# A change to a kernel

A Trainium2 kernel in raw Bass. Each change is traced through the code before it is run; then its result is given, and at the end why.

## The inputs

From the reference program:

~~~python
kernel_name = 'mk_gnn_resnorm_d2_gnn_r8_3ee653'
~~~

The reference program's inputs, by name, type and shape:

~~~text
x: float32 [6250, 64]
src: int32 [200000]
dst: int32 [200000]
edge_type_32: int32 [200000]
edge_weight: float32 [200000]
L0_gnn_weight: float32 [4, 64, 64]
L0_gnn_w_comp: float32 [32, 4]
L0_gnn_bias: float32 [64]
L1_gnn_W: float32 [64, 64]
L1_gnn_b: float32 [64]
~~~

## The kernel

This version passes the check below. Parts that the changes do not touch are left out, as marked.

~~~python
import concourse.bass as bass
from concourse import mybir
from contextlib import ExitStack
N = 6250
E = 200000
D = 64
R = 32
B = 4
P = 128
CH = 8
U = 3
WIN = 44
# ... lines 13 to 19 left out
TURNS = -(-BLOCKS // TURN)
STEPS = (ITERS + 1) * U
TILES = -(-N // P)
WB = 107
NPAD = TILES * P + max(WIN, WB)
BATCH_TILES = (7, 7, 7, 7, 7, 6, 4, 4)
BATCHES = len(BATCH_TILES)
BATCH = max(BATCH_TILES)
FIRST_TILE = [sum(BATCH_TILES[:b]) for b in range(BATCHES + 1)]
HALF = B // 2
EXTRA = -(-N // WIN)
DENSE = U * CH
QUAD = 4
QUADS = CH // QUAD
QUARTERS = U * QUADS
DENSE_CHUNKS = ITERS * DENSE
SPREAD = 7
LANE = P // QUAD
LEAST = 91
BLK = TILES * WB
KEYS = TILES * SPREAD
REACH = SPREAD - 1
OWN = SPREAD - 2
OVER = 4
DENSE_OF = [range(s * CH, s * CH + CH) for s in range(U)]
PAIRS = DENSE // 2
NODES_OF = [OWN] * (DENSE - 1) + [SPREAD]
LAST_BANK = (DENSE - 1) % 4
ROUND = 12582912.0
TURNED_AT = (11, 20, 29, 39, 48, 56, 61)
FIRST_APPLIED = TURNED_AT[0]
FIRST_REGULAR = 5
FIRST_STEPS = FIRST_REGULAR * U
TWO_HOTS = (5, 8, 12)
FIRST_KEYS_AT = (2, 4, 10)
LATER_KEYS_AT = (12, 21, 30, 40, 49)
KEY_PIECES = [(0, 1), (1, 4), (5, 10)] + [(15 + 10 * m, 10) for m in range(5)]
# ... lines 57 to 63 stand in the diff
FREED_BY = [min(b for b in range(BATCHES) if FIRST_TILE[b + 1] * P >= (v + 1) * SLOT) for v in range(EARLY_SLOTS)]
BANKS = 4
FETCHES = 4
MIXED_UNTIL = FIRST_REGULAR
FETCH_UNTIL = TURNED_AT[1] + 2
FETCHED = [i for i in range(FETCHES, FETCH_UNTIL) if i % FETCHES == FETCHES - 1]
FETCHED_ROWS = (24, 40, 32, 32)
REGISTERS = 16
NEAR = 4
KEPT = 8
GATHERED_BEHIND = {2: 5, 4: 8, 6: 9}
KEPT_FROM = ITERS * U - 5
def batches_done(b):
    return sum(at <= b for at in TURNED_AT)
def tiles_done(b):
    return FIRST_TILE[batches_done(b)]
def first_hots():
    found, unit = {}, 0
    for step in range(2, FIRST_STEPS):
        found[step] = list(range(unit, unit + (2 if step in TWO_HOTS else 1)))
        unit = found[step][-1] + 1
    assert unit == FIRST_STEPS + 1
    return found
def apart(blocks):
    return [blocks[n] for m in range(0, len(blocks), 4) for n in (m + 1, m + 3, m, m + 2) if n < len(blocks)]
LATE = (3, 6, 12, 15, 18, 27)
NORMS_OF_Y = ((0, 1), (2, 3), (4, 5), (6,), (7,))
def plan_visits():
    steps, waiting = {}, []
    for i in range(ITERS):
        last = max([e for e in QUOTA if TURNED_AT[e] + 2 <= i], default=0)
        if last and i == TURNED_AT[last] + 2:
            seen = 0 if last == 1 else OPEN[last - 1]
            of_entered = [(b, k, k + 1, k == batches_done(b) > 0) for b in apart(range(seen, OPEN[last])) for k in range(batches_done(b), last + 1)]
            of_seen = [(b, last, last + 1, False) for b in apart(range(seen))]
            waiting = of_entered + waiting + of_seen if last >= AHEAD_FROM else waiting + of_seen + of_entered
        for s in range(U):
            n = QUOTA[last][s] if last else 0
# ... lines 102 to 105 left out
    for b in apart(range(TURNED_AT[-1])) + apart(range(TURNED_AT[-1], ITERS)):
# ... lines 107 to 114 left out
    at = {unit[0]: unit for unit in high}
    return steps, late, low + of_two + [at[b] for b in (OPEN[-2] + 1, OPEN[-2], *apart(range(OPEN[-2] + 2, TURNED_AT[-1])), *apart(range(TURNED_AT[-1], ITERS)))]
VISITS, LEFT_OVER, REST = plan_visits()
UNITS = [unit for step in range(ITERS * U) for unit in VISITS[step]] + LEFT_OVER + REST
BEGUN = [sum(len(VISITS[m]) for m in range(n)) for n in range(ITERS * U + 1)]
REST_AT = len(UNITS) - len(REST)
LATE_AT = BEGUN[-1]
UNIT_WORDS = [(FIRST_TILE[end] - FIRST_TILE[k] + bool(with_partial)) * WB for _, k, end, with_partial in UNITS]
# ... lines 123 to 135 left out
COMPLETES = [max(n for n, (b, _, _, _) in enumerate(REST) if b < at) for at in TURNED_AT]
# ... lines 137 to 149 left out
assert len(TURNED_AT) == BATCHES - 1 and sum(n for _, n in KEY_PIECES) == ITERS
assert (B * SPREAD) <= LANE and TAIL <= QUAD and N - 1 + WB <= NPAD
LAST = N - (TILES - 1) * P
def gnn_two_layers(nc, x, src, dst, etype, eweight, w0, w_comp, bias0, w1, bias1, out):
# ... lines 154 to 163 left out
    partial_table = nc.dram_tensor("partial_table", (ITERS * P, WB), f32, kind="Internal").ap()
# ... lines 165 to 168 left out
    with ctx:
# ... lines 170 to 282 left out
        partials = sb("partials", [P, 2, WB])
# ... lines 284 to 292 left out
        def tile_of(u, t):
            return slots[slot_of[u]][:, t * WB:(t + 1) * WB]
# ... lines 295 to 303 left out
        def partial_of(u):
            return slots[slot_of[u]][:, UNIT_WORDS[u] - WB:UNIT_WORDS[u]]
        slot_of, used_last, loads_of, loads_until, free_at = [], [], [0] * len(slots), [], {}
        for u, (b, k, end, with_partial) in enumerate(UNITS):
            if u < BEGUN[-1]:
                step = next(n for n in range(ITERS * U) if BEGUN[n + 1] > u)
                opened = max(e for e in QUOTA if TURNED_AT[e] + 2 <= step // U)
                v = u % sum(freed_by <= opened for freed_by in FREED_BY)
            else:
                v = (EARLY_SLOTS + u - BEGUN[-1]) % SLOTS
            assert UNIT_WORDS[u] <= (SLOT if v < EARLY_SLOTS else LATE_SLOT)
            slot_of.append(v)
            used_last.append(free_at.get(v))
            free_at[v] = u
            loads_of[v] += 32 if with_partial else 16
            loads_until.append(loads_of[v])
        step_of_unit = [step for step in range(ITERS * U) for _ in VISITS[step]]
        loads_at, loads_begun = {step: [] for step in range(ITERS * U)}, 0
        for u in range(BEGUN[-1]):
            freed = (TURNED_AT[FREED_BY[slot_of[u]]] + 1) * U + 1 if used_last[u] is None else step_of_unit[used_last[u]]
            loads_begun = max(loads_begun, freed + 1, step_of_unit[u] - 2, UNITS[u][0] * U + 3 * U)
            assert loads_begun <= step_of_unit[u]
            loads_at[loads_begun].append(u)
        TOGETHER = BATCH * max(len(of) for of in NORMS_OF_Y)
        stats = sb("stats", [P, TOGETHER, 6])
        mean = sb("mean", [P, TOGETHER])
        half_diff = sb("half_diff", [P, TOGETHER])
        var_eps = sb("var_eps", [P, TOGETHER])
        std = sb("std", [P, TOGETHER])
        rstd = sb("rstd", [P, TOGETHER])
        neg_mean_rstd = sb("neg_mean_rstd", [P, TOGETHER])
        inv_deg = sb("inv_deg", [P, TILES])
        deg_scratch = sb("deg_scratch", [P, TILES])
        types_ps = pb("types_ps", [P, 512])
        coefs_ps = pb("coefs_ps", [P, 512])
        turn_ps = [types_ps, coefs_ps]
        partial_ps = coefs_ps[:, 64:64 + WB]
        dve_ps = pb("dve_ps", [P, 512])
        type_of_row = dve_ps[:, 0:1]
        win_iota = dve_ps[:, R:R + WIN]
        key_words = dve_ps[:, R + WIN:R + WIN + KEYS]
        key_iota = key_words.bitcast(f16).rearrange("p (v t) -> p v t", t=2)
        coef_w = dve_ps[:, 420:420 + CH * B].rearrange("p (c b) -> p c b", b=B)
        w_now_words = dve_ps[:, 460:460 + 3 * DENSE // 2].bitcast(i32)
        w_now = dve_ps[:, 460:460 + 3 * DENSE // 2].bitcast(bf16).rearrange("p (w j) -> p w j", w=3)
        key_now = dve_ps[:, 496:496 + QUADS]
# ... lines 350 to 359 stand in the diff
        y_ps = [window_ps, parts_ps]
        x_loaded = sem("x_loaded")
        params_loaded = sem("params_loaded")
        dst_loaded = sem("dst_loaded")
        consts_ready = sem("consts_ready")
        pool_step = sem("pool_step")
        params_zeroed = sem("params_zeroed")
        diag_ready = sem("diag_ready")
        bases_spread = sem("bases_spread")
        passes_ready = sem("passes_ready")
        start_step = sem("start_step")
        bases_read = sem("bases_read")
        base_ready = sem("base_ready")
        base_again = sem("base_again")
        rows_loaded = {a: sem(f"rows_loaded{a}") for a in (SRC, DST, WEIGHT)}
        rows_are_float = {a: sem(f"rows_are_float{a}") for a in (SRC, DST)}
        types_loaded = [sem(f"types_loaded{r}") for r in range(2)]
        type_step = sem("type_step")
        wc_step = sem("wc_step")
        wc_ready = sem("wc_ready")
        sources_ready = sem("sources_ready")
        first_rows_loaded = sem("first_rows_loaded")
        weights_ready = sem("weights_ready")
        acc_zeroed = sem("acc_zeroed")
        rows_turned = sem("rows_turned")
        edges_ready = sem("edges_ready")
        idx_ready = sem("idx_ready")
        gathers_begun = sem("gathers_begun")
        gathers_paced = sem("gathers_paced")
        counts_reset = sem("counts_reset")
        passes_begun = sem("passes_begun")
        rows_gathered = [sem(f"rows_gathered{s}") for s in range(U)]
        rows_listed = sem("rows_listed")
        bytes_listed = sem("bytes_listed")
        rows_fetched = [sem(f"rows_fetched{r}") for r in range(2)]
        types_hot = sem("types_hot")
        coefs_ready = sem("coefs_ready")
# ... lines 397 to 400 left out
        window_added = sem("window_added")
# ... lines 402 to 457 left out
        unit_read = sem("unit_read")
        unit_added = sem("unit_added")
# ... lines 460 to 475 left out
        FREE = 2 * U + 1
# ... lines 477 to 483 left out
        ALL_SUMMED = STEPS + FREE
# ... lines 485 to 487 left out
        START_BANKS = [dense_ps[0][:, :], node_ps[:, :], parts_ps[:, :], window_ps[:, 400:512]]
        def slot_is_free(step):
            return step + FREE - (U - 1)
# ... lines 491 to 496 left out
        def turned_before(h):
            return sum(at < h for at in TURNED_AT)
# ... lines 499 to 524 left out
        def load_unit(queue, u):
            b, k, end, with_partial = UNITS[u]
            v = slot_of[u]
            if used_last[u] is not None:
                queue.wait_ge(unit_read, used_last[u] + 1)
            elif v < EARLY_SLOTS:
                queue.wait_ge(x1_normed, FREED_BY[v] + 1)
            elif v < EARLY_SLOTS + n_room_slots:
                held = ITERS - 2
                queue.wait_ge(block_applied, held + 1)
                queue.wait_ge(blocks_stored[held % 2], 16 * (held // 2 + 1) + 16)
            else:
                queue.wait_ge(dense_summed, ALL_HOTS)
            queue.wait_ge(blocks_stored[b % 2], 16 * (b // 2 + 1) + 16)
            queue.dma_start(slots[v][:, 0:(FIRST_TILE[end] - FIRST_TILE[k]) * WB],
                         block_table[b * P:(b + 1) * P, FIRST_TILE[k] * WB:FIRST_TILE[end] * WB]).then_inc(unit_loaded[v], 16)
            if with_partial:
                queue.wait_ge(partials_stored[b % 2], 16 * (b // 2 + 1))
                queue.dma_start(partial_of(u), partial_table[b * P:(b + 1) * P, :]).then_inc(unit_loaded[v], 16)
        @block.sync
        def _(sp):
# ... lines 546 to 577 left out
            def fetch_rows(i):
# ... lines 579 to 582 left out
                if v == 0 and n:
                    sp.wait_ge(rows_read, FETCHED[n - 1] * U + U + FREE)
                first = sum(FETCHED_ROWS[:v])
                for r in range(first, first + FETCHED_ROWS[v], REGISTERS):
                    end = min(r + REGISTERS, first + FETCHED_ROWS[v])
                    _, found = nc.values_load_multi_w_load_instructions(
                        listed_rows[n:n + 1, r:end], engines=[mybir.EngineType.SP], min_val=0, max_val=(N - 1) * D * 4,
                        skip_runtime_bounds_check_because="sources are rows of x, as the reference takes them")
                    for p, at in zip(range(r, end), found):
                        sp.dma_start(fetched_rows[p:p + 1, :].bitcast(u8), x_bytes[:, bass.ds(at, D * 4)]).then_inc(rows_fetched[n % 2], 16)
            x_bytes = x.rearrange("(a n) f -> a (n f)", a=1).bitcast(u8)
            whole_types = etype[0:ITERS * U * CH * P].rearrange("(i q c e) -> i q c e", q=QUARTERS, c=4, e=P)
            last_types = etype[ITERS * U * CH * P:CHUNKS * P].rearrange("(c e) -> c e", e=P)
            def load_types(k, i, r):
                sp.wait_ge(types_hot, (k * (ITERS + 1) + i) * U + 1)
                for c in range(4):
                    rows = whole_types[bass.ds(i, 1), :, c, :].rearrange("i q e -> (i q) e").unsqueeze(0).to_broadcast([R, QUARTERS, P])
                    sp.dma_start(type_rows[R * c:R * c + R, r, :, :], rows).then_inc(types_loaded[r], 16)
            def load_last_types(k, r):
                sp.wait_ge(types_hot, (k * (ITERS + 1) + ITERS) * U + 1)
                for c in range(TAIL):
                    sp.dma_start(type_rows[R * c:R * c + R, r, 0, :], last_types[c:c + 1, :].to_broadcast([R, P])).then_inc(types_loaded[r], 16)
                sp.sem_inc(types_loaded[r], TYPE_LOADS - 16 * TAIL)
            def store_block(b, h):
                done = tiles_done(h)
                sp.wait_ge(chunk_copied, b * DENSE + DENSE + FREE_BANKS)
                sp.dma_start(block_table[bass.ds(b * P, P), done * WB:BLK],
                             blocks_out[:, h % 2, done:TILES, :].rearrange("p h w -> p (h w)")).then_inc(blocks_stored[h % 2], 16)
            def store_partial(b, h):
                sp.wait_ge(partial_taken, b + 1)
                sp.dma_start(partial_table[bass.ds(b * P, P), :], partials[:, h % 2, :]).then_inc(partials_stored[h % 2], 16)
            with sp.If(early == 1):
                list_rows()
                for i in range(2):
                    load_types(0, i, i)
                sp.wait_ge(bytes_listed, 1)
                for i in range(FIRST_REGULAR):
                    load_types(0, i + 2, i % 2)
# ... lines 621 to 626 stand in the diff
                        load_last_types(0, i % 2)
                    fetch_rows(i)
                    if tiles_done(i - 1):
                        store_partial(i - 1, i - 1)
                    if i == ITERS - 1:
                        for u in range(LATE_AT, LATE_AT + n_room_slots):
                            load_unit(sp, u)
                    store_block(i, i)
                for u in range(LATE_AT + n_room_slots, LATE_AT + SLOTS):
                    load_unit(sp, u)
                store_partial(ITERS - 1, ITERS - 1)
                for u in range(LATE_AT + SLOTS, len(UNITS)):
                    load_unit(sp, u)
            with sp.If(early == 0):
                with sp.Fori(0, passes) as k:
                    for i in range(2):
                        load_types(k, i, i)
                    with sp.Fori(0, ITERS // 2 - 1) as m:
                        for r in range(2):
                            load_types(k, m * 2 + (r + 2), r)
                    load_types(k, ITERS - 1, 0)
                    load_last_types(k, 1)
                sp.sem_inc(room_free, 1)
            sp.wait_ge(y_normed, BATCHES)
            sp.dma_start(out[FIRST_TILE[-2] * P:(TILES - 1) * P, :].rearrange("(t p) f -> p t f", p=P),
                         h_nodes[:, FIRST_TILE[-2]:TILES - 1, :]).then_inc(y_stored, 16)
            for p0, p1 in even(LAST):
                sp.dma_start(out[(TILES - 1) * P + p0:(TILES - 1) * P + p1, :], h_nodes[p0:p1, TILES - 1, :]).then_inc(y_stored, 16)
            sp.wait_ge(y_stored, 16 * (BATCHES + 2))
        @block.gpsimd
        def _(pool):
            nc.gpsimd.memset(ones[:, 0:P], 1.0).then_inc(pool_step, 1)
            nc.gpsimd.memset(ident[:, :], 0.0).then_inc(pool_step, 1)
            pool.wait_ge(pool_step, 2)
            nc.gpsimd.affine_select(out=ident[:, :], in_=ident[:, :], compare_op=ALU.not_equal, fill=1.0, base=0,
                                    pattern=[[-1, P]], channel_multiplier=1).then_inc(consts_ready, 1)
# ... lines 663 to 710 left out
            def reset_counts(kk):
                pool.wait_ge(group_summed, kk * STEPS + FREE)
# ... lines 713 to 762 left out
        def _(act):
# ... lines 764 to 805 left out
            for n, (bank, (i0, i1)) in enumerate(zip(START_BANKS, START_ITERS)):
                act.wait_ge(starts_spread, n + 1 if n < len(START_ITERS) - 1 else n + 2)
                nc.scalar.copy(starts[:, i0:i1, :], bank[:, 0:(i1 - i0) * DENSE].rearrange("p (i j) -> p i j", j=DENSE))
            nc.scalar.copy(tail_starts[:, :], window_ps[:, 508:508 + TAIL]).then_inc(starts_copied, 1)
# ... lines 810 to 818 left out
            def copy_part(step, q, count):
                act.wait_ge(rows_read, step + 1 + FREE)
                act.wait_ge(group_summed, step - 1 + FREE)
# ... lines 822 to 837 left out
            def copy_self(b, part, bank):
# ... lines 839 to 841 left out
                nc.scalar.copy(acc1[0:D, (FIRST_TILE[b] + t0) * P:(FIRST_TILE[b] + t1) * P],
                               bank[0:D, 0:(t1 - t0) * P]).then_inc(self_added, 1)
# ... lines 844 to 853 left out
            def begin_block(b, u, h):
# ... lines 855 to 858 left out
                nc.scalar.copy(blocks_out[:, h % 2, :, LEAST:WB], zero[:, 0:1].unsqueeze(2).to_broadcast([P, TILES, WB - LEAST])).then_inc(tail_zeroed, 1)
            def offsets_of(b, s):
                _, found = nc.values_load_multi_w_load_instructions(
                    offsets[0:1, b, DENSE_OF[s].start:DENSE_OF[s].stop], engines=[mybir.EngineType.Activation], min_val=0, max_val=WB - SPREAD,
                    skip_runtime_bounds_check_because="take_starts limits every offset to 0 to WB - SPREAD")
# ... lines 864 to 868 left out
                act.wait_ge(dense_summed, n + 1 + FREE_HOTS)
                act.wait_ge(chunk_copied, n + FREE_BANKS)
                nodes = max(NODES_OF[j], REACH)
                nc.scalar.copy(blocks_out[:, h % 2, :, bass.ds(offset, nodes)],
                               dense_ps[j % 4][:, 0:nodes * TILES].rearrange("p (w h) -> p h w", h=TILES)).then_inc(chunk_copied, 1)
            def copy_unit(b, h, s):
                for j, offset in zip(DENSE_OF[s], offsets_of(b, s)):
                    copy_chunk(b, h, j, offset)
            with act.If(early == 1):
                def index(step):
                    if step < ITERS * U:
                        index_group(rows_read, step, step, step % U, CH, 1)
                    else:
                        index_group(rows_read, step, step, 0, TAIL, U)
                for step in range(2, FIRST_STEPS):
                    copy_part(step - 2, step % 2, 1)
                    index(step + 1)
                    if step >= U:
                        for unit in first_hots()[step - 1]:
                            b, s = divmod(unit, U)
                            if s == 0:
                                begin_block(b, b // 2, b)
                            copy_unit(b, b, s)
                for i in range(FIRST_REGULAR, ITERS):
                    turned = TURNED_AT.index(i - 1) if i - 1 in TURNED_AT else None
                    for s in range(U):
                        if s == 0:
                            begin_block(i, i // 2, i)
                        if turned is not None and s == 1:
                            act.wait_ge(norm_ready, turned + 1)
                        if turned is not None and s == 2:
                            clear_upper(turned)
                        for j, offset in zip(DENSE_OF[s], offsets_of(i, s)):
                            copy_chunk(i, i, j, offset)
                            v = j - DENSE_OF[s].start
                            if turned is not None and s == 2 and v == 0:
                                copy_self(turned, 0, parts_ps)
# ... lines 906 to 913 stand in the diff
                                    last.then_inc(x1_normed, 1)
                        if turned is not None and s == 1:
                            store_x1(turned)
                        if turned is not None and s == 2:
                            copy_self(turned, 1, parts_ps)
                    if i in TURNED_AT:
                        take_root(0, TURNED_AT.index(i))
                copy_part(ITERS * U - 2, 1, 1)
                copy_part(ITERS * U - 1, 0, 1)
                copy_part(ITERS * U, 1, U)
                take_root(0, BATCHES - 1)
                store_x1(BATCHES - 1)
                clear_upper(BATCHES - 1)
                for part, bank in enumerate((parts_ps, window_ps)):
                    copy_self(BATCHES - 1, part, bank)
                for n, of in enumerate(NORMS_OF_Y[:-1]):
                    take_root(1, n)
                    for b in of:
                        normalise_all(1, b)
                        store_y(b)
                take_root(1, len(NORMS_OF_Y) - 1)
            with act.If(early == 0):
                with act.Fori(0, passes) as k:
                    with act.Fori(0, ITERS) as i:
                        with act.If(k * ITERS + i > 0):
                            for s in range(U):
                                index_group(group_summed, k * STEPS + i * U + s, i * U + s, s, CH, 1)
                    index_group(group_summed, k * STEPS + ITERS * U, ITERS * U, 0, TAIL, U)
                for b in range(BATCHES):
                    take_root(0, b)
                    if b < BATCHES - 1:
                        normalise_all(0, b)
                    store_x1(b)
                    clear_upper(b)
                    for part in range(2):
                        copy_self(b, part, sums_ps[1 + part])
                with act.Fori(0, passes) as k:
# ... lines 951 to 962 left out
        def _(pe):
            pe.sem_inc(group_summed, FREE)
            pe.sem_inc(rows_read, FREE)
# ... lines 966 to 998 left out
            for h in range(2):
                n = P if h == 0 else GROUPS - 1 - P
                at = P * h
                for k in range(QUADS):
                    firsts = first_lanes[0:n, h, QUAD * k:QUAD * k + QUAD, :].rearrange("p c l -> p (c l)")
                    nc.tensor.matmul(window_ps[:, k * GROUPS + at:k * GROUPS + at + n], firsts, ident[0:n, 0:n], start=True, stop=True)
            n, at = GROUPS - P, GROUPS - 1
            nc.tensor.matmul(window_ps[0:TAIL * LANE, at:at + 1], first_lanes[0:n, 1, CH - TAIL:CH, :].rearrange("p c l -> p (c l)"),
# ... lines 1007 to 1014 left out
            for n, (bank, (i0, i1)) in enumerate(zip(START_BANKS, START_ITERS)):
# ... lines 1016 to 1019 left out
                nc.tensor.matmul(bank[:, 0:(i1 - i0) * DENSE], ident[:, 0:1].to_broadcast([P, P]),
                                 dests[:, i0 * DENSE:i1 * DENSE], start=True, stop=True).then_inc(starts_spread, 1)
            nc.tensor.matmul(window_ps[:, 508:508 + TAIL], ident[:, 0:1].to_broadcast([P, P]),
# ... lines 1023 to 1030 left out
            def look_up_coefs(step, s, chunks, count, halves=None):
                pe.wait_ge(types_hot, step + 1 + FREE_TYPES)
                pe.wait_ge(coefs_weighted, step + 1)
                for h in halves or range(-(-chunks // 4)):
                    n = min(4, chunks - 4 * h)
                    for w in range(3):
                        last = nc.tensor.matmul(coefs_ps[:, 4 * h * B:(4 * h + n) * B], type_hot[0:n * R, s, h, :],
# ... lines 1038 to 1074 left out
            def place_parts(step, q, chunks, count, part=None):
# ... lines 1076 to 1078 left out
                pe.wait_ge(window_added, step + FREE)
                for k in part or range(quads):
                    for h in range(2):
                        last = nc.tensor.matmul(window_ps[D * h:D * h + D, 0:HALF * WIN], parts[:, q, k, :],
# ... lines 1083 to 1100 left out
            def sum_group(layer, step, s, q, use, chunks, count):
                pe.wait_ge(rows_gathered[s], use)
                pe.wait_ge(factors_ready, step + 2)
                pe.wait_ge(window_added, slot_is_free(step))
# ... lines 1105 to 1127 left out
            def transform(layer, b, bank):
                for t in range(BATCH_TILES[b]):
                    cols = slice((FIRST_TILE[b] + t) * P, (FIRST_TILE[b] + t + 1) * P)
                    if layer == 0:
                        to = bank[:, t * D:(t + 1) * D]
                        for c in range(HALF):
                            last = nc.tensor.matmul(to, acc0[:, c, cols], w0_sb[:, c, :], start=(c == 0), stop=(c == HALF - 1))
                    else:
                        last = nc.tensor.matmul(bank[:, t * (D + 1):(t + 1) * (D + 1)], acc1[0:D + 1, cols], w1_deg[:, :], start=True, stop=True)
                last.then_inc(nodes_out, 1)
            def turn_x1(b, part, bank, first):
                t0, t1 = halves_of(b)[part]
                pe.wait_ge(x1_normed, b + 1)
                for t in range(t0, t1):
                    last = nc.tensor.transpose(bank[0:D, (t - t0) * P:(t - t0 + 1) * P], x_nodes[:, FIRST_TILE[b] + t, first:first + D], ident[:, :])
                last.then_inc(x1_turned, 1)
            def sum_unit_of_block(u, to):
                b, k, end, with_partial = UNITS[u]
                v = slot_of[u]
                pe.wait_ge(unit_loaded[v], loads_until[u])
                if with_partial:
                    nc.tensor.matmul(to, ident[:, :], partial_of(u), start=True, stop=False, skip_group_check=True)
                tiles = FIRST_TILE[end] - FIRST_TILE[k]
                for t in range(tiles):
                    side = t % 2 * D
                    last = nc.tensor.matmul(to[side:side + D, :], x_nodes[:, FIRST_TILE[k] + t, 1:D + 1], tile_of(u, t),
                                            start=(not with_partial and t < 2), stop=(t >= tiles - 2), skip_group_check=True)
                last.then_inc(unit_read, 1)
            def visit_late(u):
# ... lines 1157 to 1160 left out
                if g >= BANKS:
                    pe.wait_ge(unit_added, sum(LATE_RUNS[g - BANKS]))
# ... lines 1163 to 1165 left out
                for m in range(n):
                    pe.wait_ge(unit_loaded[slot_of[u + m]], loads_until[u + m])
                    if UNITS[u + m][3]:
                        nc.tensor.matmul(to[:, m, 0:WB], ident[:, :], partial_of(u + m), start=not begun, stop=False, skip_group_check=True)
                        begun = True
                tiles = FIRST_TILE[end] - FIRST_TILE[k]
                for t in range(tiles):
                    side = t % 2 * D
                    last = nc.tensor.matmul(to[side:side + D, :, 0:WB], x_nodes[:, FIRST_TILE[k] + t, 1:D + 1], of_blocks[:, :, t * WB:(t + 1) * WB],
                                            start=(not begun and t < 2), stop=(t >= tiles - 2), skip_group_check=True)
                last.then_inc(unit_read, n)
            def use_coefs(step):
                pe.wait_ge(coefs_weighted, step + 1)
                if BEGUN[step]:
                    pe.wait_ge(unit_added, BEGUN[step])
            def transform_near(b):
                bank = y_ps[b % 2]
# ... lines 1183 to 1185 left out
                if b < BATCHES - 1:
                    pe.wait_ge(unit_added, REST_AT + 1 + COMPLETES[b])
                else:
                    pe.wait_ge(unit_added, len(UNITS))
# ... lines 1190 to 1192 left out
                for t in range(BATCH_TILES[b]):
                    cols = slice((FIRST_TILE[b] + t) * P, (FIRST_TILE[b] + t + 1) * P)
                    last = nc.tensor.matmul(bank[:, t * (D + 1):(t + 1) * (D + 1)], acc1[:, cols], w1_twice[:, :], start=True, stop=True)
                last.then_inc(nodes_out, 1)
            with pe.If(early == 1):
# ... lines 1198 to 1216 left out
                        place(*of_last, step % 2, [v - 5])
                pe.wait_ge(counts_reset, 1)
                pe.wait_ge(starts_copied, 1)
                pe.wait_ge(overs_read, 1)
                pe.wait_ge(no_node_zeroed, 1)
                look_up(0, 0)
                look_up(0, 1)
                for step in range(2, FIRST_STEPS):
                    i, s = divmod(step, U)
                    b, t = divmod(step - 2, U)
                    sum_rows(b, t, step % 2)
                    if step > 2:
                        for unit in first_hots()[step - 1]:
                            sum_unit(unit // U, unit // U, unit % U)
                    place(b, t, step % 2)
                    look_up(i, s)
                for i in range(FIRST_REGULAR, ITERS):
                    turns = TURNED_AT.index(i) if i in TURNED_AT else None
                    turned = TURNED_AT.index(i - 1) if i - 1 in TURNED_AT else None
                    taken = turned_before(i - 1)
                    for s in range(U):
                        step = i * U + s
                        j0, of_last = DENSE_OF[s].start, divmod(step - 2, U)
                        mixed = i < MIXED_UNTIL
                        for j in range(j0, j0 + (1 if mixed else 2)):
                            sum_chunk(i, i, j)
                        if taken and s == 0:
                            pe.wait_ge(self_added, 2 * taken)
                        if turns is not None and s == 1:
                            pe.wait_ge(nodes_read, turns + 1)
                        if turned is not None and s == 2:
                            pe.wait_ge(self_added, 2 * turned + 1)
                        if mixed:
                            for v in range(CH - 1):
                                between(i, s, v)
                                sum_chunk(i, i, j0 + v + 1)
                        else:
                            sum_rows(*of_last, step % 2)
                            for j in range(j0 + 2, j0 + 5):
                                sum_chunk(i, i, j)
                            place(*of_last, step % 2)
                            for j in range(j0 + 5, j0 + CH):
                                sum_chunk(i, i, j)
                        use_coefs(step)
                        if s == 2 and tiles_done(i - 1):
                            pe.wait_ge(partial_taken, i)
                        if s == 1 and tiles_done(i - 1):
                            apply_block(i - 1, i - 1)
                        for u in range(BEGUN[step], BEGUN[step + 1]):
                            sum_unit_of_block(u, visit_ps[u - BEGUN[step]])
                        if mixed:
                            look_up_coefs(step, s, CH, 1, [1])
                        else:
                            look_up(i, s)
                        if turns is not None and s == 0:
                            pe.wait_ge(window_added, (i - 1) * U + 1 + FREE)
                            transform(0, turns, parts_ps)
                        if turned is not None and s > 0:
                            turn_x1(turned, s - 1, parts_ps, 1)
                use_coefs(ITERS * U)
                apply_block(ITERS - 1, ITERS - 1)
                look_up_coefs(ITERS * U, 0, TAIL, U)
                sum_rows(ITERS - 1, 1, 1)
                place(ITERS - 1, 1, 1)
                late = [LATE_AT] + [LATE_AT + n for n in LATE]
                for u in range(late[0], late[1]):
                    visit_late(u)
                sum_rows(ITERS - 1, 2, 0)
                for u in range(late[1], late[2]):
                    visit_late(u)
                place(ITERS - 1, 2, 0)
                for u in range(late[2], late[3]):
                    visit_late(u)
                sum_parts(ITERS * U, 0, 1, ITERS * WHOLE + 16 * TAIL, TAIL, U)
                for u in range(late[3], late[4]):
                    visit_late(u)
                place_parts(ITERS * U, 1, TAIL, U)
                for u in range(late[4], late[5]):
                    visit_late(u)
                pe.wait_ge(window_added, ALL_SUMMED)
                transform(0, BATCHES - 1, window_ps)
                for u in range(late[5], late[6]):
                    visit_late(u)
                turn_x1(BATCHES - 1, 0, parts_ps, 1)
                turn_x1(BATCHES - 1, 1, window_ps, 1)
                pe.wait_ge(partial_taken, ITERS)
                pe.wait_ge(coefs_weighted, ITERS * U + 1 + U)
                for u in range(REST_AT, len(UNITS)):
                    visit_late(u)
                    if u - REST_AT == OVER_AT:
                        sum_over()
                    if u - REST_AT == TAIL_AT:
                        sum_tail()
                    if u - REST_AT in TRANSFORM_AFTER:
                        transform_near(TRANSFORM_AFTER.index(u - REST_AT))
                transform_near(BATCHES - 1)
            with pe.If(early == 0):
# ... lines 1314 to 1323 left out
                pe.wait_ge(window_added, passes * STEPS + FREE)
# ... lines 1325 to 1341 left out
                pe.wait_ge(window_added, passes * 2 * STEPS + FREE)
# ... lines 1343 to 1347 left out
        def _(dve):
# ... lines 1349 to 1357 left out
            dve.sem_inc(window_added, FREE)
# ... lines 1359 to 1471 left out
            nc.vector.scalar_tensor_tensor(window_keys[:, :, 0:whole], window_ps[:, 0:QUADS * GROUPS].rearrange("p (k g) -> p k g", g=GROUPS)[:, :, 0:whole],
                                           node_of_row[:, 0:1], first_base[:, 0:whole].unsqueeze(1).to_broadcast([P, QUADS, whole]), ALU.add, ALU.subtract)
            nc.vector.scalar_tensor_tensor(window_keys[0:TAIL * LANE, 0, whole:GROUPS], window_ps[0:TAIL * LANE, whole:GROUPS],
                                           node_of_row[0:TAIL * LANE, 0:1], first_base[0:TAIL * LANE, whole:GROUPS], ALU.add,
                                           ALU.subtract).then_inc(window_keys_ready, 1)
            for b, at in enumerate(TURNED_AT):
# ... lines 1478 to 1480 left out
            for b in range(BATCHES - 1):
                nc.vector.tensor_scalar(reached[:, b:b + 1], least_behind[:, b:b + 1], float(FIRST_TILE[b + 1] * P), None, ALU.is_lt)
                at = (OPEN[b] - 1) * U
                last = nc.vector.tensor_scalar(reached[:, BATCHES - 1 + b:BATCHES + b], first_base[0:1, at:at + 1],
                                               float(FIRST_TILE[b + 1] * P - WB), None, ALU.is_gt)
# ... lines 1486 to 1499 left out
            nc.vector.tensor_scalar(bounds[:, 2:3], bounds[:, 0:1], float(WB - SPREAD), None, ALU.is_gt)
# ... lines 1501 to 1539 left out
            def take_starts():
# ... lines 1541 to 1544 left out
                nc.vector.tensor_scalar(offsets[:, :, :], start_room, 0.0, float(WB - SPREAD), ALU.max, ALU.min).then_inc(offsets_ready, 1)
# ... lines 1546 to 1609 left out
            def weigh_parts(step, g, q, chunks, count):
# ... lines 1611 to 1618 left out
                nc.vector.tensor_tensor(coef_w[:, 0:chunks, :],
                                        coefs_ps[:, 0:chunks * B].rearrange("p (c b) -> p c b", b=B),
                                        weights[:, cols].unsqueeze(2).to_broadcast([P, chunks, B]),
                                        ALU.mult).then_inc(coefs_weighted, count)
                dve.wait_ge(rows_read, step - 1 + FREE)
# ... lines 1624 to 1630 left out
                dve.wait_ge(group_summed, step - 1 + FREE)
# ... lines 1632 to 1637 left out
            def weigh(layer, step, g, q, chunks, count):
# ... lines 1639 to 1643 left out
                dve.wait_ge(group_summed, step + FREE)
                if layer == 0:
                    dve.wait_ge(coefs_ready, step + 1)
                    nc.vector.tensor_tensor(coef_w[:, 0:chunks, :],
                                            coefs_ps[:, 0:chunks * B].rearrange("p (c b) -> p c b", b=B),
# ... lines 1649 to 1661 left out
            def add_window(layer, step, g, s, count):
                node = dve.value_load(base_int[0:1, bass.ds(g, 1)], min_val=0, max_val=N)
                dve.wait_ge(group_summed, step + 1 + FREE)
                dve.wait_ge(window_added, step + FREE)
# ... lines 1666 to 1672 left out
                last.then_inc(window_added, count)
# ... lines 1674 to 1738 left out
            def take_x1(b, bank):
# ... lines 1740 to 1743 left out
                nc.vector.tensor_tensor(above, bank[:, 0:n * D].rearrange("p (t f) -> p t f", t=n),
# ... lines 1745 to 1757 left out
            def take_y(b, bank):
# ... lines 1759 to 1761 left out
                rows = bank[:, 0:n * (D + 1)].rearrange("p (t f) -> p t f", t=n)
# ... lines 1763 to 1777 left out
            with dve.If(early == 1):
# ... lines 1779 to 1823 left out
                def add_unit(u, of, node):
                    dve.wait_ge(unit_read, u + 1)
                    settled = u - 1 if u and abs(UNITS[u][0] - UNITS[u - 1][0]) > 1 else u
                    if settled > 0:
                        dve.wait_ge(unit_added, settled)
                    nc.vector.tensor_tensor(acc1[:, bass.ds(node, WB)], acc1[:, bass.ds(node, WB)], of, ALU.add).then_inc(unit_added, 1)
                def list_over():
                    dve.wait_ge(over_step, 6)
                    _, chunks = nc.values_load_multi_w_load_instructions(
                        over_chunk[0:1, 0:OVER], engines=[mybir.EngineType.DVE], min_val=0, max_val=DENSE_CHUNKS - 1,
                        skip_runtime_bounds_check_because="a chunk's number is one of 1 to DENSE_CHUNKS, or 0 where none is listed")
                    all_starts = starts[:, :, :].rearrange("p i j -> p (i j)")
                    for m, c in enumerate(chunks):
                        at = bass.ds(c, 1)
                        nc.vector.tensor_scalar(over_weights[:, m:m + 1], dests[:, at], float(OWN), over_ok[:, m:m + 1],
                                                ALU.is_equal, ALU.mult).then_inc(over_step, 1)
                        nc.vector.tensor_copy(over_idx[:, m:m + 1], sources[:, at])
                        nc.vector.tensor_scalar(over_node[:, m:m + 1], all_starts[0:1, at], float(OWN), None, ALU.add)
                        dve.wait_ge(over_step, 7 + m)
                        last = nc.vector.tensor_tensor(over_weights[:, m:m + 1], over_weights[:, m:m + 1], weights[:, at], ALU.mult)
                    last.then_inc(over_weighed, 1)
                def add_over(u):
                    _, nodes = nc.values_load_multi_w_load_instructions(
                        over_node[0:1, 0:OVER], engines=[mybir.EngineType.DVE], min_val=0, max_val=N + SPREAD,
                        skip_runtime_bounds_check_because="a node of a listed chunk is one of N, and the first chunk's first stands where none is listed")
                    dve.wait_ge(self_added, 2 * BATCHES)
                    dve.wait_ge(upper_cleared, BATCHES)
                    dve.wait_ge(over_summed, 1)
                    dve.wait_ge(unit_added, u)
                    for m, node in enumerate(nodes):
                        if m:
                            dve.wait_ge(over_added, m)
                        nc.vector.tensor_tensor(acc1[0:D, bass.ds(node, 1)], acc1[0:D, bass.ds(node, 1)], over_sums[:, m:m + 1],
                                                ALU.add).then_inc(over_added, 1)
                def add_tail(u):
                    node = dve.value_load(base_int[0:1, ITERS * U:ITERS * U + 1], min_val=0, max_val=N)
                    dve.wait_ge(tail_summed, 1)
                    dve.wait_ge(over_added, OVER)
                    dve.wait_ge(unit_added, u)
                    nc.vector.tensor_tensor(acc1[0:D, bass.ds(node, WIN)], acc1[0:D, bass.ds(node, WIN)], tail_sums,
                                            ALU.add).then_inc(tail_added, 1)
                def take_of(step):
                    if step % U == 1 and tiles_done(step // U - 1):
                        take_partial(step // U - 1, step // U - 1)
                    for u in range(BEGUN[step], BEGUN[step + 1]):
                        add_unit(u, visit_ps[u - BEGUN[step]], node_of(UNITS[u][0]))
                def add_late(u):
                    g = RUN_OF[u]
                    add_unit(u, runs_ps[g % BANKS][:, u - LATE_RUNS[g][0], 0:WB], node_of(UNITS[u][0]))
                for i in range(FIRST_REGULAR, ITERS):
                    turns = TURNED_AT.index(i) if i in TURNED_AT else None
                    turned = TURNED_AT.index(i - 1) if i - 1 in TURNED_AT else None
                    taken = turned_before(i - 1)
                    for s in range(U):
                        step = i * U + s
                        if s == 1 and turns is not None:
                            take_x1(turns, parts_ps)
                        types(i, i // 2, i, s)
                        back(*divmod(step - U, U))
                        front(*divmod(step - 1, U), (step - 1) % 2)
                        if taken and s == 1:
                            dve.wait_ge(self_added, 2 * taken)
                            dve.wait_ge(upper_cleared, taken)
                        take_of(step - 1)
                        if s == 0 and turned is not None:
                            end_norm(0, turned)
                        if s < U - 1:
                            make_hots(i, s + 1)
                        elif i < ITERS - 1:
                            make_hots(i + 1, 0)
                        if s == 0 and turns is not None:
                            add_bias(turns)
                        if s == 0 and i == ITERS - 1:
                            add_bias(BATCHES - 1)
                        if step >= KEPT_FROM:
                            keep_nodes((step - KEPT_FROM) * KEPT, (step - KEPT_FROM) * KEPT + KEPT)
                        if s == 1 and turns is not None:
                            begin_norm(0, turns)
                        if i == FIRST_REGULAR + 1 and s == 0:
                            list_over()
                        if s == 1 and i in LATER_KEYS_AT:
                            make_keys(len(FIRST_KEYS_AT) + LATER_KEYS_AT.index(i))
                compare_types(0, ITERS // 2, 1, 0, TAIL, U)
                back(ITERS - 1, 0)
                front(ITERS - 1, U - 1, 0)
# ... lines 1909 to 1925 left out
                take_x1(BATCHES - 1, window_ps)
# ... lines 1927 to 2026 left out
~~~

## The check

Each version is built for the chip and then run in the instruction-level simulator with its race detector on. The run must end, and the outputs must be finite and agree with the reference within bounds. A version can fail by a data race, a semaphore race, a deadlock, NaN or inf, wrong values, a read of memory that it has not written, or a refusal by the build. The simulator fills memory that was never written with NaN and refuses most reads of bytes that still belong to an earlier tile.

## Change 1, to the kernel above

~~~diff
--- before.py
+++ after.py
@@ -57,7 +57,8 @@
 MOST_KEYS = 10
 CHECKED_AT = TURNED_AT[-1]
 OPEN = (8, 18, 27, 36, 46, 54, 59)
-QUOTA = {1: (1, 1, 1), 2: (1, 1, 1), 3: (2, 1, 2), 4: (3, 2, 2), 5: (3, 3, 3), 6: (3, 3, 3)}
+QUOTA = {1: (1, 1, 1), 2: (1, 1, 1), 3: (2, 1, 2), 4: (3, 2, 2), 5: (3, 3, 3), 6: (6, 6, 6)}
+MANY_FROM = TURNED_AT[6] + 2
 AHEAD_FROM = 5
 SLOT = BATCH * P
 EARLY_SLOTS = (TILES - BATCH_TILES[-1]) * P // SLOT
@@ -350,10 +351,10 @@
         chunk_iota = dve_ps[:, R:R + SPREAD]
         sums_ps = [pb(f"sums_ps{s}", [P, 512]) for s in range(U)]
         node_ps = pb("node_ps", [P, 512])
-        visit_ps = [coefs_ps[:, at:at + WB] for at in (176, 284, 392)]
         dense_ps = [pb("dense_ps", [P, 512]), node_ps, types_ps, sums_ps[2]]
         runs_ps = [bank[:, 0:JOINED * 108].rearrange("p (n w) -> p n w", w=108) for bank in dense_ps]
         window_ps, parts_ps = sums_ps[0], sums_ps[1]
+        visit_ps = [bank[:, at:at + WB] for bank, at in ((coefs_ps, 176), (coefs_ps, 284), (coefs_ps, 392), (window_ps, 96), (window_ps, 204), (window_ps, 312))]
         over_ps = sums_ps[2]
         over_sums = coefs_ps[0:D, 0:OVER]
         tail_sums = partial_ps[0:D, 0:WIN]
@@ -621,6 +622,9 @@
                     fetch_rows(i)
                     store_block(i, i)
                 for i in range(FIRST_REGULAR, ITERS):
+                    if i >= MANY_FROM:
+                        for u in (u for s in range(U) for u in loads_at[i * U + s]):
+                            load_unit(sp, u)
                     if i < ITERS - 2:
                         load_types(0, i + 2, i % 2)
                     elif i == ITERS - 2:
@@ -906,8 +910,9 @@
                             if v == (3 if i < MIXED_UNTIL else 0):
                                 copy_part(i * U + (s - 2), (i + s) % 2, 1)
                                 index(i * U + s + 1)
-                                for u in loads_at[i * U + s]:
-                                    load_unit(act, u)
+                                if i < MANY_FROM:
+                                    for u in loads_at[i * U + s]:
+                                        load_unit(act, u)
                             if turned is not None and s == 1 and v < BATCH_TILES[turned]:
                                 last = normalise(x_nodes, turned, v)
                                 if v == BATCH_TILES[turned] - 1:
~~~

### Trace

1. The diff, hunk by hunk.
 - Constants: `QUOTA[6]` goes from (3,3,3) to (6,6,6), and `MANY_FROM = TURNED_AT[6] + 2` = 63 is new. `UNITS`, `BEGUN`, the slot plan and `loads_at` follow from the quota.
 - PSUM: `visit_ps` grows from three to six areas. The new ones are `window_ps` columns 96:203, 204:311 and 312:419. The definition moves below that of `window_ps`.
 - SP: for i >= 63, all of an iteration's `load_unit` calls from `loads_at` run first in the iteration. Touched: `slots`, `unit_loaded`, and waits on `unit_read`, `x1_normed`, `blocks_stored`, `partials_stored`.
 - ACT: its `load_unit` calls are limited to i < 63.

2. Plan size. E/P gives 1563 chunks and DENSE is 24, so ITERS = 65 and TAIL = 3. Quota 6 applies at i = 63 and 64, which are steps 189 to 194. The units that become available follow from the printed comprehensions:
 - last 1: 29
 - last 2: 11+18 = 29
 - last 3: 11+27 = 38
 - last 4: 13+36 = 49
 - last 5: 10+46 = 56
 - last 6: 7+54 = 61

 Step capacities are 27, 30, 45, 56, 45, and then 18 before the change or 36 after it. If a step takes what is waiting, the remainders are 2, 1, 0, 0, 11. At i = 63 there are 72 units, leaving 54 before and 36 after. No step of the last two runs short.

3. Do the fixed `LATE` marks still fit? PE visits `LATE_AT` to `LATE_AT + 27`, then starts at `REST_AT`, so `LEFT_OVER` must hold 27 units. The passing code had 54 waiting, so 27 were taken as late and the rest went elsewhere. With 36 waiting, 27 can still be supplied and 9 remain. The lines that cut the list (102 to 105) are left out, as are some assertions. The numbers allow the same cut, and both remainders are multiples of three. `COMPLETES` is derived from `REST`.

4. Slots. EARLY_SLOTS = 5760//896 = 6. `FREED_BY` is 0,1,2,3,4,6, so the modulus is 6 once `opened` is 6. Six units in one step therefore take six different slots. A slot used at step 189 is next used at 190: `freed + 1` = 190, so `loads_begun <= step_of_unit[u]` holds by equality. At the turn from modulus 5 to 6, slots last used at 188 give 189. Slot 5 has no earlier user: freed = 62*3+1 = 187, so 188 <= 189. The term `UNITS[u][0] * U + 3 * U` is at most 58*3+9 = 183. The build assertion holds.

5. Can a load overwrite a slot still being read? `load_unit` waits for `unit_read >= used_last[u] + 1`, and `last.then_inc(unit_read, 1)` sits on the final matmul of that unit. The Trainium skill's TensorE page says matmuls complete in program order, so the count proves that the reads are over. Slot 5's first load waits for `x1_normed` 7, the same condition on either queue.

6. Two queues increment `unit_loaded[v]`. Could ACT's last load and SP's first on one slot be in flight together? SP's load needs `unit_read` of the previous user, and PE issued that only after `unit_loaded[v] >= loads_until`. The earlier DMA has fully landed by then. The two DMAs of a unit with a partial share the semaphore, and PE waits for the full 32. Closed.

7. Does SP's early position form a cycle? At i = 63 SP may hold on a step 191 unit until PE has read step 190.
 - Types for i = 64 were requested at i = 62. Only the tail's types come after the hold, and they are used after the loop.
 - The block buffer for i = 64 shares parity with 62, and `store_block(62, 62)` was issued at i = 62.
 - Partial 62 reuses the buffer of 60, and partial 63 that of 61; `store_partial(61, 61)` was issued at i = 62.

 At i = 64 the last load holds for step 193. PE there needs `apply_block(63)` from `blocks_out`, on chip, and at step 194 partial 63 taken into the buffer of 61. Neither needs a store that SP has yet to issue. Blocks loaded have b <= 58, stored long before. `fetch_rows` works only up to about i = 22. No cycle is found.

8. New PSUM columns. `place_parts` writes `window_ps[..., 0:HALF * WIN]` = 0:88, below 96. The highest visit column is 418, inside the 512-column bank. `START_BANKS` uses 400:512 only in setup. The next large use is `transform(0, BATCHES - 1, window_ps)`, columns 0:256. Before it stands `use_coefs(ITERS * U)`, which waits for `unit_added >= BEGUN[195]`, so DVE has read every visit area.

9. Reuse between steps: at step 190 PE would overwrite area 3. `use_coefs(step)` waits for `unit_added >= BEGUN[190]` before any visit, and it counts the six adds of step 189. DVE makes them through `take_of(step - 1)`, whose loop indexes `visit_ps` 0 to 5 and waits for `unit_read`. The order closes for all six areas.

10. Do accumulation flags in `window_ps` clash? The PSUM page says a first matmul clears bits for the whole bank and quadrants. A visit's matmuls are consecutive on PE and finish before the next group; `place` is also one consecutive call. No group is open while another clears, and cleared bits leave data intact. Each visit starts with its own start on both sides, or with a full 128-partition partial.

11. Bank sharing between PE writes and DVE reads: `back` can read 0:88 while visits write 96 and up, and DVE can read area 3 while PE writes area 4. The skill warns of a collision by bank and quadrant. In `coefs_ps`, though, the checked kernel already has DVE reading visit 0 at 176 while PE writes visit 1 at 284, with no wait between them. So the check accepts disjoint columns. The bytes here are disjoint too.

12. Order of the adds into `acc1`: `add_unit` skips only its immediate predecessor, and only when the blocks differ by more than 1. Order inside `apart` is m+1, m+3, m, m+2, with differences 2, 3, 2 and 3 across groups. Moving step boundaries does not change that rule. Layer 2 coverage is unchanged if step 3's cut holds.

13. Forecast: the riskiest access is the visit into `window_ps`, closed by `use_coefs` through `unit_added` and by 88 < 96. The remaining risk is in the hidden cut and assertions of the late plan, and in collision checking of the shared bank. No printed line leads to a failure.

Verdict before the run: it passes the check (chance of passing: 77 in 100).

### Result

The version failed with a data race.

~~~text
PsumBankConflict: PSUM bank conflict (core 0): PE WRITE(sums_ps0) and the earlier DVE READ(sums_ps0) both use PSUM bank 3, partitions 0-31, and nothing orders them: the earlier instruction is DVE instruction #3236 and engine PE is only synchronized with DVE instructions through #3228.
Prior Instruction I-55743 : DVE TensorTensor out=[dt.float32@acc_room_set:R[DVE_tmp_55746][[12758, 128], [6379, 2], [1, 44]]] in=[dt.float32@acc_room_set:R[DVE_tmp_55746][[12758, 128], [6379, 2], [1, 44]], dt.float32@sums_ps0_set:[[512, 128], [1, 88]]] op=AluOpType.add  update:S[window_added]++1
Current Instruction I-43495 :  PE Matmult wait:S[unit_loaded1]>=1040 out=[dt.float32@sums_ps0_set+96:[[512, 128], [1, 107]]] in=[dt.float32@acc_room_set+7917:[[12758, 128], [1, 107]], dt.float32@ident_set:[[128, 128], [1, 128]]] start_tensor_calc=True stop_tensor_calc=False tile_size=(128, 128) tile_position=(0, 0) 
~~~

## Trying a fix

DVE TensorTensor #3236 (I-55743) reads columns 0:88 of `sums_ps0`, which is `window_ps`, and increments `window_added`. PE Matmult I-43495 writes column 96, the fourth area of the changed `visit_ps`. It is in the same bank 3, partitions 0-31, and PE is ordered only through #3228. At `step`, PE places group `step - 2`, then visits; `use_coefs` awaits units, not that window's add. Step 11's `coefs_ps` comparison misleads: `take_of` likely follows that step's look-up through `front`. The reverse pair is open too: `place` can write 0:88 while DVE reads the previous step's areas 3 to 5. A repair must order both directions. Waits on PE from `MANY_FROM` do so and keep six areas.

~~~diff
--- before.py
+++ after.py
@@ -1260,4 +1260,6 @@
                             for j in range(j0 + 2, j0 + 5):
                                 sum_chunk(i, i, j)
+                            if i >= MANY_FROM:
+                                pe.wait_ge(unit_added, BEGUN[step])
                             place(*of_last, step % 2)
                             for j in range(j0 + 5, j0 + CH):
@@ -1268,4 +1270,6 @@
                         if s == 1 and tiles_done(i - 1):
                             apply_block(i - 1, i - 1)
+                        if i >= MANY_FROM:
+                            pe.wait_ge(window_added, step - 1 + FREE)
                         for u in range(BEGUN[step], BEGUN[step + 1]):
                             sum_unit_of_block(u, visit_ps[u - BEGUN[step]])
~~~

Group `step - 2` raises `window_added` to `step - 1 + FREE`, so visits follow its read. `unit_added >= BEGUN[step]` puts `place` after the last step's area reads. The new risk is a deadlock: DVE must reach `back` of group `step - 2` without this step's visits or look-up. The printed order allows it, also after step 194, where `compare_types` needs only tail types already requested. Left-out waits and the late plan remain uncertain. Chance of passing: 77 in 100.

The patched version passed the check.

The run confirms the two waits together; neither was tested alone, and the patched version was not run on a chip. The fault is cured and all six areas stay, with more order than needed: the three `coefs_ps` visits and `look_up(i, s)` now also wait for the window's add, which gives up that overlap, and at step 189 the wait before `place` guards no window visit. That `take_of` follows the same step's look-up, and that the reverse pair was open, rest partly on left-out lines.

## Why change 1 failed

The deciding rule comes from the message and from the Trainium skill's PSUM page: two engines conflict by bank and quadrant, even at disjoint columns. Before the change, the steady loop's printed PE writes to `window_ps` came from `place`, and `place_parts` waits for `window_added`. On a chip, accesses that overlap in time would do harm: that page reports `PSUM_COLLISION`, status 1004 and wrong read data.

The trace in hindsight. Step 11 went wrong. It named the failing pair, "`back` can read 0:88 while visits write 96 and up", cited the bank and quadrant rule, then dismissed it because "the check accepts disjoint columns".

That precedent was assumed. In `coefs_ps`, `look_up(i, s)` follows all visits of the step on PE, and DVE's `front` likely needs those coefficients before `take_of`. The printed `weigh` shows such a `coefs_ready` wait; the early path's own wait is left out. By the same order DVE could not read area 3 while PE wrote area 4 of the same step, so that half of step 11 was likely wrong too.

Step 8 compared columns and ordered only the late `transform` behind the area reads, and step 10 tested only accumulation bits. Step 13 called the visit into `window_ps` closed by `use_coefs` and by 88 < 96, and neither orders it behind the add in `back`. Step 9 covered visit against visit, never `place` against DVE's area reads. The wait printed in `place_parts` is for `window_added` at `step + FREE`, where `step` is the group's own number. For group n-2, DVE likely reaches that value in `back` of its step n, before `take_of(n - 1)`. As parts of these functions are left out, a second conflict there is only inferred. No message names it, and the patched version orders it.

To carry over. When a new tile is put in a PSUM bank that another engine already reads or writes, pair the accesses of the two engines to the same bank and quadrant, and find the wait, or the chain of waits, that orders each pair. Before citing an existing shared bank as precedent, trace which wait keeps its accesses apart.
